# A change to a kernel

A Trainium2 kernel in raw Bass. Each change is traced through the code before it is run; then its result is given, and at the end why.

## The inputs

The reference program's inputs, by name, type and shape:

~~~text
L0_attn_x: float32 [2, 512, 256]
L0_attn_Wq: float32 [256, 256]
L0_attn_bq: float32 [256]
L0_attn_Wk: float32 [256, 256]
L0_attn_bk: float32 [256]
L0_attn_Wv: float32 [256, 256]
L0_attn_bv: float32 [256]
L0_ffn_gate_w: float32 [64, 256]
L0_ffn_w_gate_up: float32 [64, 352, 256]
L0_ffn_w_down: float32 [64, 256, 176]
L0_ffn_ws_gate_up: float32 [704, 256]
L0_ffn_ws_down: float32 [256, 352]
~~~

## The kernel

This version passes the check below. Parts that the changes do not touch are left out, as marked.

~~~python
from contextlib import ExitStack
import concourse.bass as bass
from concourse import mybir
P = 128
T, H = 1024, 256
NC = T // P
E, TOPK, F = 64, 6, 176
FS = 352
HEADS, D = 8, 32
HG = P // D
NG = H // P
SEQ_CHUNKS = 4
ROW = H + E
EXTRA = 2
TILES = E + EXTRA
RING = 16
TILE_BITS = 7
F1 = P
F2 = F - F1
W1C = 2 * 2 * F + H
ACC_ROWS = T + P
BIG = 3.0e38
UNCHOSEN = 4096.0
SKIP = 4096
C32 = {}
_at = 0
for _n, _w in (("ident", P), ("mask8", 8), ("padrow", 1), ("iota_e", E), ("iota_s", P), ("hmask", HG),
               ("gc", NG), ("bdmask", P), ("kscale", H), ("qscale", NG * P), ("decay", HEADS * P)):
    C32[_n] = (_at, _at + _w)
    _at += _w
C32W = _at
C32_LATE = C32["hmask"][0]
LATE = 4
AHEAD = 8
FIRST_LOADS = 12
WARM_UP = 14
PACE = 3
LOOP_PACE = 2
C16 = {}
_at = 0
for _n, _w in (("tri", P), ("ones", P), ("place", 240), ("tok", NC * E), ("tokc", NC)):
# ... lines 42 to 44 left out
def build(nc, x, wq, wkv, bq, bkv, gate, sgu, sdn, w1, w2, c32, c16, out):
    f32, f16, i32 = mybir.dt.float32, mybir.dt.float16, mybir.dt.int32
    ALU = mybir.AluOpType
    ACT = mybir.ActivationFunctionType
    AX = mybir.AxisListType.X
    table = nc.dram_tensor("table", [T, ROW], f32, kind="Internal").ap()
    acc = [nc.dram_tensor(f"acc{k}", [ACC_ROWS, H], f32, kind="Internal").ap() for k in range(2)]
    with ExitStack() as ctx:
        def sb(name, shape, dt=f32):
            return ctx.enter_context(nc.sbuf_tensor(name, shape, dt))
        def sem(name):
            return ctx.enter_context(nc.semaphore(name))
        k32 = sb("k32", [P, C32W])
        k16 = sb("k16", [P, C16W], f16)
        def c_32(n):
            return k32[:, C32[n][0]:C32[n][1]]
        def c_16(n):
            return k16[:, C16[n][0]:C16[n][1]]
        ident = c_32("ident")
        def slab(name, words):
            return sb(name, [P, words])
        def view(s, at, *dims, dt=f32):
            n = 1
            for d in dims:
                n *= d
            v = s[:, at:at + n * mybir.dt.size(dt) // 4]
            if dt != f32:
                v = v.bitcast(dt)
            names = "abcd"[:len(dims)]
            return v.rearrange(f"p ({' '.join(names)}) -> p {' '.join(names)}", **dict(zip(names, dims)))
# ... lines 75 to 79 left out
        qT = view(x_slab, 0, NG, T)
# ... lines 81 to 90 left out
        LG = NC * (E + 2)
        NE = NC * E
# ... lines 93 to 96 left out
        exm = view(route, 2 * LG + NE, NC, E)
        rank_i = sb("rank_i", [P, NE], i32)
        digits = slab("digits", AHEAD * ROW)
        qT_lo = view(digits, 0, NG, T)
        lo_i = view(digits, 0, NE, dt=i32)
        hi_i = view(digits, NE, NE, dt=i32)
        lo_h = view(digits, 2 * NE, NE, dt=f16)
# ... lines 104 to 106 left out
        state = view(route, 0, 2, NG, P)
# ... lines 108 to 134 left out
        with nc.sbuf_tensor("w1_ring", [P, RING * W1C], f32) as ring:
            w1_sb = view(ring, 0, RING, W1C)
        with nc.sbuf_tensor("first_slots", [P, FIRST_LOADS * W1C], f32), \
                nc.sbuf_tensor("xn_hi", [P, NG, T], f32) as xn_hi, nc.sbuf_tensor("xn_lo0", [P, T], f32) as xn_lo0:
            pass
        qsT = sb("qsT", [P, NG, T])
        kT_hi, kT_lo = sb("kT_hi", [P, NG, T]), sb("kT_lo", [P, NG, T])
        sact_hi, sact_lo = sb("sact_hi", [P, 3, T]), sb("sact_lo", [P, 3, T])
        qbd_hi, qbd_lo = sb("qbd_hi", [P, 2, HG, P]), sb("qbd_lo", [P, 2, HG, P])
        sdn_hi = sb("sdn_hi", [P, 3, H])
        slab("end_of_ring", RING * W1C - 3 * NG * T - 6 * T - 4 * HG * P - 3 * H)
        q_round = kT_lo
        with nc.sbuf_tensor("first_w2_slots", [P, FIRST_LOADS * H], f32), \
                nc.sbuf_tensor("wkv_lo", [P, NG, 2 * H], f32) as wkv_lo:
            pass
        w2_slab = slab("w2_slab", RING * H)
        w2_sb = view(w2_slab, 0, RING, H)[0:F2]
        ks = view(w2_slab, 0, NC, H)
        stmp = view(w2_slab, NC * H, 2, 512)
        pT = view(w2_slab, NC * H + 1024, 2, HG * P)
        gcol = sb("gcol", [P, AHEAD], i32)
        scol = sb("scol", [P, 8], i32)
        rows = view(digits, 0, AHEAD, ROW)
# ... lines 158 to 160 left out
        sdn_lo = xT_both[:, 0:3, :]
# ... lines 162 to 164 left out
        with nc.sbuf_tensor("xn_lo1", [P, T], f32) as xn_lo1:
# ... lines 166 to 168 left out
        kv = sb("kv", [P, NC, 2 * H])
        with nc.sbuf_tensor("one_hots", [P, 24 * NE // 2], f32) as hots:
            lo_hot = view(hots, 0, NC * 8, 16, 8, dt=f16)
            hi_hot = view(hots, 16 * NE // 2, 8, NC, E, dt=f16)
        with nc.sbuf_tensor("routed_sums", [P, 2 * NC * H], f32) as sums:
# ... lines 174 to 176 left out
        w_lo = view(w_split, 4 * 4 * F, 2, 4 * F)
        sgu_sb = sb("sgu_sb", [P, NG, 2 * FS])
        res = sb("res", [P, 2, H])
        ps = [ctx.enter_context(nc.psum_tensor(f"ps{b}", [P, 512], f32)) for b in range(8)]
        x_in = [sem(f"x_in{n}") for n in range(4)]
        ident_in = sem("ident_in")
        c16_in = sem("c16_in")
# ... lines 184 to 220 left out
        late_in = sem("late_in")
        acc_in, x_again_in = sem("acc_in"), sem("x_again_in")
        sgu_ps, stmp_sb = sem("sgu_ps"), sem("stmp_sb")
        kvb_ready, qs_ready, ks_ready = sem("kvb_ready"), sem("qs_ready"), sem("ks_ready")
        prod_sb, shi_sb, slo_sb = sem("prod_sb"), sem("shi_sb"), sem("slo_sb")
        q_rounded, q_low, sdn_hi_ready, sdn_lo_ready = (
            sem("q_rounded"), sem("q_low"), sem("sdn_hi_ready"), sem("sdn_lo_ready"))
        qhi_sb, qlo_sb = sem("qhi_sb"), sem("qlo_sb")
        kT_ps, kT_a, kT_v = sem("kT_ps"), sem("kT_a"), sem("kT_v")
        s_ps, p_sb = sem("s_ps"), sem("p_sb")
        o_ps, st_ps, st_sb = sem("o_ps"), sem("st_ps"), sem("st_sb")
        xab_ready, res_sb = sem("xab_ready"), sem("res_sb")
# ... lines 233 to 237 left out
        acc_v = [a.rearrange("(c p) h -> p c h", p=P) for a in acc]
        def rr(ap):
            return ap.bitcast(mybir.dt.float32r)
        def bc(ap, shape):
            return ap.unsqueeze(2).to_broadcast(shape)
        ov_steps = sem("ov_steps")
        LO_POOL = 3
        LISTED = (8, 12)
        def fetched_at(k):
            if k < RING - AHEAD:
                return k
            return k - LATE if RING - AHEAD <= k - LATE < RING + EXTRA - AHEAD else None
# ... lines 250 to 262 left out
            def load_expert(slot, e):
                sp.dma_start(w1_sb[:, slot, :], w1[e, :, :]).then_inc(w_in[slot], 16)
                sp.dma_start(w2_sb[:, slot, :], w2[e, :, :]).then_inc(w_in[slot], 16)
# ... lines 266 to 322 left out
        def _(pool):
# ... lines 324 to 332 left out
            G = nc.gpsimd
# ... lines 334 to 355 left out
            def gather(r):
                pool.indirect_dma_start(
                    out=rows[:, r, :], out_offset=None, in_=table,
                    in_offset=bass.IndirectOffsetOnAxis(ap=gcol[:, r:r + 1], axis=0),
                    bounds_check=T - 1, oob_is_err=False).then_inc(rows_in[r], 16)
            def scatter(k):
                pool.indirect_dma_start(
                    out=acc[k % 2], out_offset=bass.IndirectOffsetOnAxis(ap=scol[:, k % 8:k % 8 + 1], axis=0),
                    in_=y[:, k % 4, :], in_offset=None, compute_op=ALU.add).then_inc(acc_done[k % 2], 16)
# ... lines 365 to 367 left out
            def fetch(t, k):
                pool.wait_ge(gcol_ready, t + 2)
                pool.sem_inc(pool_waited, 1)
                gather(k % AHEAD)
            def store(t, k):
                pool.wait_ge(y_sb, t + 1)
                pool.wait_ge(scol_ready, t + 1)
                pool.wait_ge(acc_done[k % 2], (t - k) * 8 + 16 * (k // 2 + 1))
                pool.sem_inc(pool_waited, 1)
                scatter(k)
# ... lines 378 to 388 left out
            with pool.If(n_ov > 0):
                with pool.Fori(0, n_ov) as j:
                    pool.wait_ge(ov_idx_ready, j + 1)
                    pool.sem_inc(pool_waited, 1)
                    pool.indirect_dma_start(
                        out=rows[:, 0, :], out_offset=None, in_=table,
                        in_offset=bass.IndirectOffsetOnAxis(ap=ov_idx[:, 0:1], axis=0),
                        bounds_check=T - 1, oob_is_err=False).then_inc(ov_rows_in, 16)
                    pool.wait_ge(y_sb, j + (TILES + 1))
                    pool.wait_ge(acc_done[0], j * 16 + 16 * (TILES // 2 + 1))
# ... lines 399 to 401 left out
                        in_=y[:, 0, :], in_offset=None, compute_op=ALU.add).then_inc(acc_done[0], 16)
            pool.wait_ge(y_ps, n_ov + TILES)
            pool.sem_inc(pool_waited, 1)
            pool.wait_ge(q_rounded, 1)
            for g in range(NG):
                ins = G.tensor_tensor(qT_lo[:, g, :], qT[:, g, :], q_round[:, g, :], ALU.subtract)
                ins.then_inc(q_low, 1)
            pool.wait_ge(sdn_hi_ready, 2)
            G.tensor_tensor(rr(sdn_lo[:, 0:2, :]), sdn_sb[:, 0:2, :], sdn_hi[:, 0:2, :], ALU.subtract)\
                .then_inc(sdn_lo_ready, 1)
            last = FS - 2 * P
            G.tensor_tensor(rr(sdn_lo[0:last, 2, :]), sdn_sb[0:last, 2, :], sdn_hi[0:last, 2, :], ALU.subtract)\
                .then_inc(sdn_lo_ready, 1)
            pool.wait_ge(late_in, 32)
            pool.wait_ge(q_low, NG)
            def q_low_heads(u):
                c, g = u // 2, u % 2
                if u >= 2:
                    pool.wait_ge(s_ps, u - 1)
                G.tensor_tensor(rr(qbd_lo[:, u % 2, :, :]),
                                qT_lo[:, g, c * P:(c + 1) * P].unsqueeze(1).to_broadcast([P, HG, P]),
                                bc(c_32("hmask"), [P, HG, P]), ALU.mult).then_inc(qlo_sb, 1)
            def low_product(n):
                rows_n = P if n % 3 < 2 else last
                cols = slice((n // 3) * 512, (n // 3 + 1) * 512)
                pool.wait_ge(shi_sb, n + 1)
                G.tensor_tensor(rr(sact_lo[0:rows_n, n % 3, cols]), sprod[0:rows_n, n % 2, :],
                                sact_hi[0:rows_n, n % 3, cols], ALU.subtract).then_inc(slo_sb, 1)
            for n in range(5):
                low_product(n)
                if n in (1, 2):
                    q_low_heads(n - 1)
            for c in range(NC):
                if c < NC - 1:
                    q_low_heads(2 * c + 2)
                    q_low_heads(2 * c + 3)
                if c == 0:
                    low_product(5)
                    pool.wait_ge(acc_in, 32)
                    pool.wait_ge(x_again_in, 32)
                G.tensor_tensor(acc_sb[1][:, c, :], acc_sb[1][:, c, :], acc_sb[0][:, c, :], ALU.add)\
                    .then_inc(pool_step, 1)
                pool.wait_ge(pool_step, c + 1)
# ... lines 445 to 447 left out
        def _(act_e):
            act_e.wait_ge(var_ready, 1)
            nc.scalar.activation(rs[:, 1, :], rs[:, 0, :], ACT.Sqrt).then_inc(std_ready, 1)
            for n in range(2):
                act_e.wait_ge(xnT_ps, n + 1)
                nc.scalar.copy(xnT[:, 0, n * 512:(n + 1) * 512], ps[n][:]).then_inc(xnT_a, 1)
            for k, ready in enumerate((xnT_a, xnT_v)):
                act_e.wait_ge(ready, 2)
                nc.scalar.copy(rr(xn_hi[:, k, :]), xnT[:, k, :]).then_inc(xhi_ready, 1)
            act_e.wait_ge(wkv_in, 16)
            nc.scalar.copy(rr(wkv_hi), wkv_sb[:]).then_inc(wkv_hi_ready, 1)
            act_e.wait_ge(shifted_ready, 1)
            for c in range(NC):
# ... lines 461 to 474 left out
            def split_w(i, k):
                t = i * RING + k
                act_e.wait_ge(w_in[k % RING], i * 32 + 32 * (k // RING + 1))
                if not (isinstance(t, int) and t < 4):
                    act_e.wait_ge(gu_ps, t - 3)
                nc.scalar.copy(rr(w_hi[:, k % 4, :]), w1_sb[:, k % RING, 0:4 * F]).then_inc(whi_sb, 1)
            def evac_xT(t, k):
                act_e.wait_ge(xT_ps, t + 1)
                if not (isinstance(t, int) and t < 2):
                    act_e.wait_ge(gu_ps, t - 1)
                nc.scalar.copy(rr(xT[:, k % 2, :]), ps[k % 2][:, 0:H]).then_inc(xT_sb, 1)
            def silu(t, k):
                act_e.wait_ge(gu_ps, t + 1)
                if not (isinstance(t, int) and t < 2):
                    act_e.wait_ge(act_sb, t - 1)
                nc.scalar.activation(sg[:, k % 2, :], ps[2 + k % 2][:, 0:F], ACT.Silu).then_inc(sg_sb, 1)
            def evac_aT(t, k):
                act_e.wait_ge(aT_ps, t + 1)
                if not (isinstance(t, int) and t < 2):
                    act_e.wait_ge(y_ps, t - 1)
                nc.scalar.copy(aT[:, k % 2, :], ps[4 + k % 2][:, 0:2 * P]).then_inc(aT_sb, 1)
            def evac_y(t, k, first):
                act_e.wait_ge(y_ps, t + 1)
                if not first:
                    act_e.wait_ge(acc_done[k % 2], (t - k) * 8 + 16 * (k // 2))
                nc.scalar.copy(y[:, k % 4, :], ps[6 + k % 2][:, 0:H]).then_inc(y_sb, 1)
# ... lines 501 to 511 left out
            def expert_act(i, k, ahead=3):
                t = i * RING + k
                if not (isinstance(t, int) and t < 2):
                    evac_y(t - 2, k - 2, isinstance(t, int) and t < 6)
                if ahead >= 3:
                    split_w(i, k + 3)
                if ahead >= 1:
                    silu(t + 1, k + 1)
                if ahead >= 2:
                    evac_xT(t + 2, k)
                evac_aT(t, k)
# ... lines 523 to 533 left out
            with act_e.If(n_ov > 0):
                with act_e.Fori(0, n_ov) as j:
                    act_e.wait_ge(ov_w_in, j * 32 + 32)
                    nc.scalar.copy(rr(w_hi[:, 0, :]), w1_sb[:, 0, 0:4 * F]).then_inc(whi_sb, 1)
                    act_e.wait_ge(xT_ps, j + (TILES + 1))
                    nc.scalar.copy(rr(xT[:, 0, :]), ps[0][:, 0:H]).then_inc(xT_sb, 1)
                    act_e.wait_ge(gu_ps, j + (TILES + 1))
                    nc.scalar.activation(sg[:, 0, :], ps[2][:, 0:F], ACT.Silu).then_inc(sg_sb, 1)
                    act_e.wait_ge(aT_ps, j + (TILES + 1))
                    nc.scalar.copy(aT[:, 0, :], ps[4][:, 0:2 * P]).then_inc(aT_sb, 1)
                    act_e.wait_ge(y_ps, j + (TILES + 1))
                    act_e.wait_ge(acc_done[0], j * 16 + 16 * (TILES // 2 + 1))
                    nc.scalar.copy(y[:, 0, :], ps[6][:, 0:H]).then_inc(y_sb, 1)
            act_e.wait_ge(y_ps, n_ov + TILES)
            nc.scalar.copy(rr(q_round[:]), qT[:]).then_inc(q_rounded, 1)
            act_e.wait_ge(shared_in, 64)
            last = FS - 2 * P
            nc.scalar.copy(rr(sdn_hi[:, 0:2, :]), sdn_sb[:, 0:2, :]).then_inc(sdn_hi_ready, 1)
            nc.scalar.copy(rr(sdn_hi[0:last, 2, :]), sdn_sb[0:last, 2, :]).then_inc(sdn_hi_ready, 1)
            def high_product(n):
                rows_n = P if n % 3 < 2 else last
                act_e.wait_ge(prod_sb, n + 1)
                nc.scalar.copy(rr(sact_hi[0:rows_n, n % 3, (n // 3) * 512:(n // 3 + 1) * 512]),
                               sprod[0:rows_n, n % 2, :]).then_inc(shi_sb, 1)
            def q_high_heads(u):
                c, g = u // 2, u % 2
                if u >= 2:
                    act_e.wait_ge(s_ps, u - 1)
                for h in range(HG):
                    ins = nc.scalar.activation(rr(qbd_hi[:, u % 2, h, :]), qT[:, g, c * P:(c + 1) * P], ACT.Identity,
                                               scale=c_32("hmask")[:, h:h + 1])
                ins.then_inc(qhi_sb, 1)
            act_e.wait_ge(late_in, 32)
            for n in range(6):
                act_e.wait_ge(sgu_ps, n + 1)
                if n >= 2:
                    act_e.wait_ge(prod_sb, n - 1)
                rows_n = P if n % 3 < 2 else last
                nc.scalar.activation(stmp[0:rows_n, n % 2, :], ps[(n % 2) * 2][0:rows_n, :], ACT.Silu)\
                    .then_inc(stmp_sb, 1)
                if n >= 1:
                    high_product(n - 1)
                if n in (1, 2):
                    q_high_heads(n - 1)
                if n in (3, 4):
                    half = n - 3
                    act_e.wait_ge(kT_ps, half + 1)
                    for g in range(NG):
                        nc.scalar.copy(rr(kT_hi[:, g, half * 512:(half + 1) * 512]), ps[4 + 2 * g + half][:])\
                            .then_inc(kT_a, 1)
            for u in range(2, 2 * NC):
                q_high_heads(u)
                if u == 2:
                    high_product(5)
        @block.vector
        def _(dve):
            step = [0]
            def link(ins):
                step[0] += 1
                ins.then_inc(dve_step, 1)
                dve.wait_ge(dve_step, step[0])
            V = nc.vector
# ... lines 596 to 609 left out
            for c in range(NC):
                V.tensor_scalar(tab[:, c, 0:H], x_sb[:, c, :], mv[:, c, 0:1], rs[:, 2, c:c + 1],
                                ALU.subtract, ALU.mult).then_inc(xn_ready, 1)
            V.memset(lg[:, :, E:E + 2], BIG)
            V.memset(ov_ones[:], 1.0)
# ... lines 615 to 659 left out
            def indices(lst, tmp, g_out, s_out):
                V.tensor_scalar(tmp[0], lst, 0.0, float(SKIP + 1), ALU.is_equal, ALU.mult)
                link(V.tensor_scalar(tmp[1], lst, 0.0, c_32("padrow"), ALU.is_equal, ALU.mult))
                V.scalar_tensor_tensor(g_out, lst, -1.0, tmp[0], ALU.add, ALU.add)
                return V.scalar_tensor_tensor(s_out, lst, -1.0, tmp[1], ALU.add, ALU.add)
# ... lines 665 to 675 left out
            def gate_up(t, k, comb):
                dve.wait_ge(sg_sb, t + 1)
                if not (isinstance(t, int) and t < 2):
                    dve.wait_ge(aT_ps, t - 1)
                V.scalar_tensor_tensor(act[:, k % 2, 0:F], ps[2 + k % 2][:, F:2 * F], comb, sg[:, k % 2, :],
                                       ALU.mult, ALU.mult).then_inc(act_sb, 1)
            def w_low(t, k):
                dve.wait_ge(whi_sb, t + 1)
                if not (isinstance(t, int) and t < 2):
                    dve.wait_ge(gu_ps, t - 1)
                V.tensor_tensor(rr(w_lo[:, k % 2, :]), w1_sb[:, k % RING, 0:4 * F], w_hi[:, k % 4, :],
                                ALU.subtract).then_inc(wlo_sb, 1)
            def x_low(t, k):
                dve.wait_ge(xT_sb, t + 1)
                V.tensor_tensor(rr(xT_lo[:, k % 2, :]), ps[k % 2][:, 0:H], xT[:, k % 2, :], ALU.subtract)\
                    .then_inc(xlo_sb, 1)
            def extra_expert(n, chained):
                chained(V.tensor_scalar(ov_one[:, n, :], ov[:, 1, :], ov_j[:], None, ALU.is_gt))
                chained(V.scalar_tensor_tensor(ov_one[:, n, :], ov[:, 2, :], ov_j[:], ov_one[:, n, :],
                                               ALU.is_le, ALU.mult))
                chained(V.tensor_tensor(ov[:, 3, :], ov_one[:, n, :], c_32("iota_e"), ALU.mult))
                chained(V.tensor_reduce(ov_s[:, 0:1], ov[:, 3, :], AX, ALU.add))
                V.tensor_copy(ov_e[:, n:n + 1], ov_s[0:1, 0:1]).then_inc(ov_expert_ready, 1)
            def extra_base(n, chained):
                chained(V.tensor_tensor(ov[:, 3, :], ov_one[:, n, :], ov[:, 2, :], ALU.mult))
                chained(V.tensor_reduce(ov_s[:, 1:2], ov[:, 3, :], AX, ALU.add))
                chained(V.scalar_tensor_tensor(ov_first[:, n:n + 1], ov_s[:, 1:2], float(-P), ov_base[:],
                                               ALU.mult, ALU.add))
                V.tensor_scalar(ov_j[:], ov_j[:], 1.0, None, ALU.add)
                chained(V.tensor_scalar(ov_base[:], ov_base[:], float(P), None, ALU.add))
            def extra_select(n, chained):
                chained(V.tensor_tensor(ov_sel[:], rank_f[:].rearrange("p (c e) -> p c e", e=E),
                                        ov_one[:, n, :].unsqueeze(1).to_broadcast([P, NC, E]), ALU.mult))
            def extra_place(n, chained):
                chained(V.tensor_reduce(ov_rank[:], ov_sel[:], AX, ALU.add))
                chained(V.tensor_scalar(ov_adj[:], ov_rank[:], ov_first[:, n:n + 1], None, ALU.subtract))
            def hot_half(n):
                part, shape = slice(n * (NC // 2), (n + 1) * (NC // 2)), [P, NC // 2, P]
                return V.tensor_tensor(ov_hot[:, part, :], c_32("iota_s").unsqueeze(1).to_broadcast(shape),
                                       bc(ov_adj[:, part], shape), ALU.is_equal)
            def extra_hot(n, chained):
                hot_half(0)
            def extra_hot_rest(n, chained):
                hot_half(1).then_inc(ov_hot_ready, 1)
            def extra_weight(r, n, chained):
                chained(V.tensor_tensor(ov_comb[:], rows[:, r, H:ROW], ov_one[:, n, :], ALU.mult))
                chained(V.tensor_reduce(ov_s[:, 4:5], ov_comb[:], AX, ALU.add))
            def extra_indices(n, bank):
                dve.wait_ge(ov_list_ps, n + 1)
                lst = bank[:, H:H + 1]
                link(indices(lst, (ov_t[:, 0:1], ov_t[:, 1:2]), gidx[:, E + n:E + n + 1], sidx[:, E + n:E + n + 1]))
# ... lines 727 to 775 left out
                def olink(ins):
                    count[0] += 1
                    ins.then_inc(ov_steps, 1)
                    dve.wait_ge(ov_steps, j * OV_LINKS + count[0])
# ... lines 780 to 784 left out
                olink(V.tensor_scalar(ov_t[:, 1:2], lst, 0.0, c_32("padrow"), ALU.is_equal, ALU.mult))
# ... lines 786 to 797 left out
            OV_LINKS = 14
            with dve.If(n_ov > 0):
                with dve.Fori(0, n_ov) as j:
                    ov_body(j)
            dve.wait_ge(late_in, 32)
            def bias_kv(c):
                V.tensor_tensor(kv[:, c, :], kv[:, c, :], bkv_sb[:], ALU.add).then_inc(kvb_ready, 1)
            dve.wait_ge(kv_sb, NC)
            dve.wait_ge(q_sb, 4)
# ... lines 807 to 810 left out
            for n in range(6):
# ... lines 812 to 816 left out
                if n >= 2:
                    dve.wait_ge(slo_sb, n - 1)
                V.tensor_tensor(sprod[0:rows_n, n % 2, :], ps[(n % 2) * 2 + 1][0:rows_n, :], stmp[0:rows_n, n % 2, :],
                                ALU.mult).then_inc(prod_sb, 1)
                if n < 2:
                    for f in extra[4 + 2 * n:6 + 2 * n]:
                        f()
                    if n == 1:
                        dve.wait_ge(kvb_ready, NC)
                        for c in range(NC):
                            V.tensor_tensor(ks[:, c, :], kv[:, c, 0:H], c_32("kscale"), ALU.mult).then_inc(ks_ready, 1)
                elif n in (3, 4):
                    dve.wait_ge(q_low, NG)
                    half = n - 3
                    for g in range(NG):
                        dve.wait_ge(kT_a, NG * half + g + 1)
                        part = slice(half * 512, (half + 1) * 512)
                        V.tensor_tensor(rr(kT_lo[:, g, part]), ps[4 + 2 * g + half][:], kT_hi[:, g, part],
                                        ALU.subtract).then_inc(kT_v, 1)
                elif n == 2:
                    for g in range(NG):
                        V.tensor_tensor(qsT[:, g, :].rearrange("p (c i) -> p c i", i=P),
                                        qT[:, g, :].rearrange("p (c i) -> p c i", i=P),
                                        c_32("qscale")[:, g * P:(g + 1) * P].unsqueeze(1).to_broadcast([P, NC, P]),
                                        ALU.mult).then_inc(qs_ready, 1)
            n_state = 0
            for u in range(2 * NC):
                c, g = u // 2, u % 2
                dve.wait_ge(s_ps, u + 1)
                if u >= 2:
                    dve.wait_ge(o_ps, u - 1)
                V.tensor_tensor(pT[:, u % 2, :], ps[u % 2][:],
                                c_32("decay")[:, g * HG * P:(g + 1) * HG * P], ALU.mult).then_inc(p_sb, 1)
                if u >= 2 and u % 2 == 0:
                    finish = c - 1
                    dve.wait_ge(xab_ready, finish + 1)
                    dve.wait_ge(o_ps, 2 * (finish + 1))
                    if finish >= 2:
                        dve.wait_ge(out_done[finish % 2], 16 * (finish // 2))
                    V.tensor_tensor(res[:, finish % 2, :], ps[4 + finish % 2][:, 0:H], acc_sb[1][:, finish, :],
                                    ALU.add).then_inc(res_sb, 1)
                if c % SEQ_CHUNKS < SEQ_CHUNKS - 1:
                    m = c % SEQ_CHUNKS
                    n_state += 1
                    dve.wait_ge(st_ps, n_state)
                    if m == 0:
                        V.tensor_tensor(state[:, 0, g, :], ps[6 + n_state % 2][:, 0:P], c_32("bdmask"), ALU.mult)\
                            .then_inc(st_sb, 1)
                    else:
                        dve.wait_ge(st_sb, n_state - 1)
                        link(V.tensor_tensor(st_t[:], ps[6 + n_state % 2][:, 0:P], c_32("bdmask"), ALU.mult))
                        V.scalar_tensor_tensor(state[:, m % 2, g, :], state[:, (m - 1) % 2, g, :],
                                               c_32("gc")[:, g:g + 1], st_t[:], ALU.mult, ALU.add).then_inc(st_sb, 1)
            dve.wait_ge(xab_ready, NC)
            dve.wait_ge(o_ps, 2 * NC)
            dve.wait_ge(out_done[(NC - 1) % 2], 16 * ((NC - 1) // 2))
            V.tensor_tensor(res[:, (NC - 1) % 2, :], ps[4 + (NC - 1) % 2][:, 0:H], acc_sb[1][:, NC - 1, :],
                            ALU.add).then_inc(res_sb, 1)
        @block.tensor
        def _(pe):
# ... lines 877 to 897 left out
            def q_unit(m):
                g, n = m // 2, m % 2
                if m >= 2:
                    pe.wait_ge(q_sb, m - 1)
                for k in range(NG):
                    ins = mm(ps[m % 2][:], wq_sb[:, k, g * P:(g + 1) * P], xnT[:, k, n * 512:(n + 1) * 512],
                             start=(k == 0), stop=(k == NG - 1))
                ins.then_inc(q_ps, 1)
# ... lines 906 to 922 left out
            def kv_chunk(c):
                if c >= 4:
                    pe.wait_ge(kv_sb, c - 3)
                part = slice(c * P, (c + 1) * P)
                for k in range(NG):
                    passes = ((xn_hi[:, k, part], wkv_hi), (xn_lo[k][:, part], wkv_hi), (xn_hi[:, k, part], wkv_lo))
                    for n, (a, b) in enumerate(passes):
                        ins = mm(ps[c % 4][:], rr(a), rr(b[:, k, :]), start=(k == 0 and n == 0),
                                 stop=(k == NG - 1 and n == 2))
                ins.then_inc(kv_ps, 1)
# ... lines 933 to 948 left out
            def trans_x(t, k, rows_sem, rows_val, r):
                pe.wait_ge(rows_sem, rows_val)
                if not (isinstance(t, int) and t < 2):
                    pe.wait_ge(xlo_sb, t - 1)
                for h in range(NG):
                    ins = nc.tensor.transpose(ps[k % 2][:, h * P:(h + 1) * P], rows[:, r, h * P:(h + 1) * P], ident)
                ins.then_inc(xT_ps, 1)
# ... lines 956 to 969 left out
            def trans_act(t, k):
                pe.wait_ge(act_sb, t + 1)
                if not (isinstance(t, int) and t < 2):
                    pe.wait_ge(aT_sb, t - 1)
                for h in range(2):
                    ins = nc.tensor.transpose(ps[4 + k % 2][:, h * P:(h + 1) * P],
                                              act[:, k % 2, h * P:(h + 1) * P], ident)
                ins.then_inc(aT_ps, 1)
            def token_list(bank):
                for c in range(NC):
                    ins = mm(bank[:, H:H + 1], ov_hot[:, c, :], k16[:, C16["tokc"][0] + c:C16["tokc"][0] + c + 1],
                             start=(c == 0), stop=(c == NC - 1))
                ins.then_inc(ov_list_ps, 1)
            def down(t, k, slot, listed=None):
                if not (isinstance(t, int) and t < 2):
                    pe.wait_ge(y_sb, t - 1)
                if listed is not None:
                    pe.wait_ge(ov_hot_ready, listed + 1)
                    token_list(ps[6 + k % 2])
                pe.wait_ge(aT_sb, t + 1)
                mm(ps[6 + k % 2][:, 0:H], aT[:, k % 2, 0:P], w1_sb[:, slot, 4 * F:W1C], start=True, stop=False)
                mm(ps[6 + k % 2][:, 0:H], aT[0:F2, k % 2, P:2 * P], w2_sb[0:F2, slot, :],
                   start=False, stop=True).then_inc(y_ps, 1)
# ... lines 993 to 997 left out
            def expert_pe(i, k, ahead=2, first=False, listed=None):
                t = i * RING + k
                if ahead >= 1:
                    k1 = k + 1
                    gate_up(t + 1, k1, k1 % RING, w_in[k1 % RING], i * 32 + 32 * (k1 // RING + 1))
                if ahead >= 2:
                    k2 = k + 2
                    trans_x(t + 2, k2, rows_in[k2 % AHEAD], i * (16 * (RING // AHEAD)) + 16 * (k2 // AHEAD + 1),
                            k2 % AHEAD)
                trans_act(t, k)
                if not first:
                    down(t - 1, k - 1, (k - 1) % RING, listed)
# ... lines 1010 to 1030 left out
            for m in range(6):
                n, f = m // 3, m % 3
                fw = P if f < 2 else FS - 2 * P
                if m in (3, 4):
# ... lines 1035 to 1038 left out
                    for c in range(4 * half, 4 * half + 4):
                        for g in range(NG):
                            ins = nc.tensor.transpose(ps[4 + 2 * g + half][:, (c % 4) * P:(c % 4 + 1) * P],
                                                      kv[:, c, g * P:(g + 1) * P], ident)
                    ins.then_inc(kT_ps, 1)
                if m >= 2:
                    pe.wait_ge(prod_sb, m - 1)
                else:
                    pe.wait_ge(y_sb, TILES)
                for o in range(2):
                    for k in range(NG):
                        ins = mm(ps[(m % 2) * 2 + o][0:fw, :], sgu_sb[:, k, o * FS + f * P:o * FS + f * P + fw],
                                 xnT[:, k, n * 512:(n + 1) * 512], start=(k == 0), stop=(k == NG - 1))
                ins.then_inc(sgu_ps, 1)
            def scores(u):
                c, g = u // 2, u % 2
                if u >= 2:
                    pe.wait_ge(p_sb, u - 1)
                else:
                    pe.wait_ge(prod_sb, 5)
                pe.wait_ge(qhi_sb, u + 1)
                pe.wait_ge(qlo_sb, u + 1)
                passes = ((kT_hi, qbd_hi), (kT_lo, qbd_hi), (kT_hi, qbd_lo))
                for n, (a, b) in enumerate(passes):
                    ins = mm(ps[u % 2][:], rr(a[:, g, c * P:(c + 1) * P]),
                             rr(b[:, u % 2, :, :].rearrange("p h i -> p (h i)")), start=(n == 0), stop=(n == 2))
                ins.then_inc(s_ps, 1)
            pe.wait_ge(kT_a, 2 * NG)
            pe.wait_ge(kT_v, 2 * NG)
            pe.wait_ge(qs_ready, NG)
            pe.wait_ge(ks_ready, NC)
            scores(0)
            n_state = 0
            for u in range(2 * NC):
                c, g, m = u // 2, u % 2, (u // 2) % SEQ_CHUNKS
                bank = ps[4 + c % 2]
                if u + 1 < 2 * NC:
                    scores(u + 1)
                if m < SEQ_CHUNKS - 1:
                    n_state += 1
                    if n_state >= 3:
                        pe.wait_ge(st_sb, n_state - 2)
                    mm(ps[6 + n_state % 2][:, 0:P], ks[:, c, g * P:(g + 1) * P], kv[:, c, H + g * P:H + (g + 1) * P],
                       start=True, stop=True).then_inc(st_ps, 1)
                if g == 0:
                    if c == 0:
                        pe.wait_ge(sdn_lo_ready, 2)
                    if c % 4 == 0:
                        pe.wait_ge(slo_sb, 3 if c < 4 else 6)
                    if c >= 2:
                        pe.wait_ge(res_sb, c - 1)
                    for f in range(3):
                        fw = P if f < 2 else FS - 2 * P
                        for n, (a, b) in enumerate(((sact_hi, sdn_hi), (sact_lo, sdn_hi), (sact_hi, sdn_lo))):
                            mm(bank[:, 0:H], rr(a[0:fw, f, c * P:(c + 1) * P]), rr(b[0:fw, f, :]),
                               start=(f == 0 and n == 0), stop=False)
                if m > 0:
                    pe.wait_ge(st_sb, (c // SEQ_CHUNKS) * 2 * (SEQ_CHUNKS - 1) + 2 * (m - 1) + g + 1)
                    mm(bank[:, g * P:(g + 1) * P], qsT[:, g, c * P:(c + 1) * P], state[:, (m - 1) % 2, g, :],
                       start=False, stop=False)
                pe.wait_ge(p_sb, u + 1)
                for h in range(HG):
                    at = g * P + h * D
                    ins = mm(bank[:, at:at + D], pT[:, u % 2, h * P:(h + 1) * P], kv[:, c, H + at:H + at + D],
                             start=False, stop=(h == HG - 1 and g == 1))
                ins.then_inc(o_ps, 1)
def _constants():
    import numpy as np
    p = np.arange(P)
    betas = np.linspace(np.log2(1.0 / 32.0), np.log2(1.0 / 512.0), HEADS).astype(np.float32)
    g = (np.float32(1.0) - np.exp2(betas).astype(np.float32)).astype(np.float64)
    a = {}
    a["ident"] = np.eye(P)
    a["mask8"] = (p[:, None] % 8 == np.arange(8)[None, :])
    a["padrow"] = (T + 1 + p)[:, None]
    a["iota_e"] = np.tile(np.arange(E), (P, 1))
    a["iota_s"] = np.tile(np.arange(P), (P, 1))
    a["hmask"] = (p[:, None] // D == np.arange(HG)[None, :])
    head = np.arange(NG)[None, :] * HG + p[:, None] // D
    a["gc"] = g[head] ** P
    a["bdmask"] = (p[:, None] // D == p[None, :] // D)
    a["kscale"] = g[np.arange(H)[None, :] // D] ** (P - 1 - p)[:, None]
    a["qscale"] = (g[head][:, :, None] ** (p + 1)[None, None, :]).reshape(P, NG * P)
    diff = p[None, None, :] - p[:, None, None]
    a["decay"] = np.where(diff >= 0, g[None, :, None] ** np.maximum(diff, 0), 0.0).reshape(P, HEADS * P)
    c32 = np.concatenate([np.asarray(a[n], np.float32) for n in C32], 1)
    b = {}
    b["tri"] = (p[:, None] < p[None, :])
    b["ones"] = np.ones((P, P))
    b["place"] = (np.arange(240)[None, :] - 112 == p[:, None] // 8)
    tok = np.arange(NC)[None, :] * P + p[:, None] + 1
    b["tok"] = np.repeat(tok, E, axis=1)
    b["tokc"] = tok
    c16 = np.concatenate([np.asarray(b[n], np.float16) for n in C16], 1)
    return c32, c16
def kernel(**inputs):
# ... lines 1135 to 1138 left out
    def halves(w):
        return np.ascontiguousarray(w.reshape(NG, P, -1).transpose(1, 0, 2))
# ... lines 1141 to 1158 left out
    args = [nc.dram_tensor(f"in_{n}", a.shape, mybir.dt.from_np(a.dtype), kind="ExternalInput").ap()
            for n, a in arrays.items()]
    out = nc.dram_tensor("out", (T, H), mybir.dt.float32, kind="ExternalOutput").ap()
# ... lines 1162 to 1165 left out
~~~

## The check

Each version is built for the chip and then run in the instruction-level simulator with its race detector on. The run must end, and the outputs must be finite and agree with the reference within bounds. A version can fail by a data race, a semaphore race, a deadlock, NaN or inf, wrong values, a read of memory that it has not written, or a refusal by the build. The simulator fills memory that was never written with NaN and refuses most reads of bytes that still belong to an earlier tile.

## Change 1, to the kernel above

~~~diff
--- before.py
+++ after.py
@@ -24,12 +24,11 @@
 SKIP = 4096
 C32 = {}
 _at = 0
-for _n, _w in (("ident", P), ("mask8", 8), ("padrow", 1), ("iota_e", E), ("iota_s", P), ("hmask", HG),
-               ("gc", NG), ("bdmask", P), ("kscale", H), ("qscale", NG * P), ("decay", HEADS * P)):
+for _n, _w in (("ident", P), ("mask8", 8), ("padrow", 1), ("iota_e", E), ("iota_s", P), ("gc", NG), ("bdmask", P), ("kscale", H), ("qscale", NG * P), ("decay", HEADS * P)):
     C32[_n] = (_at, _at + _w)
     _at += _w
 C32W = _at
-C32_LATE = C32["hmask"][0]
+C32_LATE = C32["gc"][0]
 LATE = 4
 AHEAD = 8
 FIRST_LOADS = 12
@@ -97,7 +96,6 @@
         exm = view(route, 2 * LG + NE, NC, E)
         rank_i = sb("rank_i", [P, NE], i32)
         digits = slab("digits", AHEAD * ROW)
-        qT_lo = view(digits, 0, NG, T)
         lo_i = view(digits, 0, NE, dt=i32)
         hi_i = view(digits, NE, NE, dt=i32)
         lo_h = view(digits, 2 * NE, NE, dt=f16)
@@ -138,12 +136,10 @@
                 nc.sbuf_tensor("xn_hi", [P, NG, T], f32) as xn_hi, nc.sbuf_tensor("xn_lo0", [P, T], f32) as xn_lo0:
             pass
         qsT = sb("qsT", [P, NG, T])
-        kT_hi, kT_lo = sb("kT_hi", [P, NG, T]), sb("kT_lo", [P, NG, T])
+        kT = sb("kT", [P, NG, T])
         sact_hi, sact_lo = sb("sact_hi", [P, 3, T]), sb("sact_lo", [P, 3, T])
-        qbd_hi, qbd_lo = sb("qbd_hi", [P, 2, HG, P]), sb("qbd_lo", [P, 2, HG, P])
         sdn_hi = sb("sdn_hi", [P, 3, H])
-        slab("end_of_ring", RING * W1C - 3 * NG * T - 6 * T - 4 * HG * P - 3 * H)
-        q_round = kT_lo
+        slab("end_of_ring", RING * W1C - 2 * NG * T - 6 * T - 3 * H)
         with nc.sbuf_tensor("first_w2_slots", [P, FIRST_LOADS * H], f32), \
                 nc.sbuf_tensor("wkv_lo", [P, NG, 2 * H], f32) as wkv_lo:
             pass
@@ -177,7 +173,8 @@
         w_lo = view(w_split, 4 * 4 * F, 2, 4 * F)
         sgu_sb = sb("sgu_sb", [P, NG, 2 * FS])
         res = sb("res", [P, 2, H])
-        ps = [ctx.enter_context(nc.psum_tensor(f"ps{b}", [P, 512], f32)) for b in range(8)]
+        banks = ctx.enter_context(nc.psum_tensor("ps", [P, 8, 512], f32))
+        ps = [banks[:, b, :] for b in range(8)]
         x_in = [sem(f"x_in{n}") for n in range(4)]
         ident_in = sem("ident_in")
         c16_in = sem("c16_in")
@@ -223,9 +220,7 @@
         sgu_ps, stmp_sb = sem("sgu_ps"), sem("stmp_sb")
         kvb_ready, qs_ready, ks_ready = sem("kvb_ready"), sem("qs_ready"), sem("ks_ready")
         prod_sb, shi_sb, slo_sb = sem("prod_sb"), sem("shi_sb"), sem("slo_sb")
-        q_rounded, q_low, sdn_hi_ready, sdn_lo_ready = (
-            sem("q_rounded"), sem("q_low"), sem("sdn_hi_ready"), sem("sdn_lo_ready"))
-        qhi_sb, qlo_sb = sem("qhi_sb"), sem("qlo_sb")
+        sdn_hi_ready, sdn_lo_ready = sem("sdn_hi_ready"), sem("sdn_lo_ready")
         kT_ps, kT_a, kT_v = sem("kT_ps"), sem("kT_a"), sem("kT_v")
         s_ps, p_sb = sem("s_ps"), sem("p_sb")
         o_ps, st_ps, st_sb = sem("o_ps"), sem("st_ps"), sem("st_sb")
@@ -402,43 +397,23 @@
                         in_=y[:, 0, :], in_offset=None, compute_op=ALU.add).then_inc(acc_done[0], 16)
             pool.wait_ge(y_ps, n_ov + TILES)
             pool.sem_inc(pool_waited, 1)
-            pool.wait_ge(q_rounded, 1)
-            for g in range(NG):
-                ins = G.tensor_tensor(qT_lo[:, g, :], qT[:, g, :], q_round[:, g, :], ALU.subtract)
-                ins.then_inc(q_low, 1)
             pool.wait_ge(sdn_hi_ready, 2)
             G.tensor_tensor(rr(sdn_lo[:, 0:2, :]), sdn_sb[:, 0:2, :], sdn_hi[:, 0:2, :], ALU.subtract)\
                 .then_inc(sdn_lo_ready, 1)
             last = FS - 2 * P
             G.tensor_tensor(rr(sdn_lo[0:last, 2, :]), sdn_sb[0:last, 2, :], sdn_hi[0:last, 2, :], ALU.subtract)\
                 .then_inc(sdn_lo_ready, 1)
-            pool.wait_ge(late_in, 32)
-            pool.wait_ge(q_low, NG)
-            def q_low_heads(u):
-                c, g = u // 2, u % 2
-                if u >= 2:
-                    pool.wait_ge(s_ps, u - 1)
-                G.tensor_tensor(rr(qbd_lo[:, u % 2, :, :]),
-                                qT_lo[:, g, c * P:(c + 1) * P].unsqueeze(1).to_broadcast([P, HG, P]),
-                                bc(c_32("hmask"), [P, HG, P]), ALU.mult).then_inc(qlo_sb, 1)
             def low_product(n):
                 rows_n = P if n % 3 < 2 else last
                 cols = slice((n // 3) * 512, (n // 3 + 1) * 512)
                 pool.wait_ge(shi_sb, n + 1)
                 G.tensor_tensor(rr(sact_lo[0:rows_n, n % 3, cols]), sprod[0:rows_n, n % 2, :],
                                 sact_hi[0:rows_n, n % 3, cols], ALU.subtract).then_inc(slo_sb, 1)
-            for n in range(5):
+            for n in range(6):
                 low_product(n)
-                if n in (1, 2):
-                    q_low_heads(n - 1)
+            pool.wait_ge(acc_in, 32)
+            pool.wait_ge(x_again_in, 32)
             for c in range(NC):
-                if c < NC - 1:
-                    q_low_heads(2 * c + 2)
-                    q_low_heads(2 * c + 3)
-                if c == 0:
-                    low_product(5)
-                    pool.wait_ge(acc_in, 32)
-                    pool.wait_ge(x_again_in, 32)
                 G.tensor_tensor(acc_sb[1][:, c, :], acc_sb[1][:, c, :], acc_sb[0][:, c, :], ALU.add)\
                     .then_inc(pool_step, 1)
                 pool.wait_ge(pool_step, c + 1)
@@ -545,7 +520,6 @@
                     act_e.wait_ge(acc_done[0], j * 16 + 16 * (TILES // 2 + 1))
                     nc.scalar.copy(y[:, 0, :], ps[6][:, 0:H]).then_inc(y_sb, 1)
             act_e.wait_ge(y_ps, n_ov + TILES)
-            nc.scalar.copy(rr(q_round[:]), qT[:]).then_inc(q_rounded, 1)
             act_e.wait_ge(shared_in, 64)
             last = FS - 2 * P
             nc.scalar.copy(rr(sdn_hi[:, 0:2, :]), sdn_sb[:, 0:2, :]).then_inc(sdn_hi_ready, 1)
@@ -555,15 +529,6 @@
                 act_e.wait_ge(prod_sb, n + 1)
                 nc.scalar.copy(rr(sact_hi[0:rows_n, n % 3, (n // 3) * 512:(n // 3 + 1) * 512]),
                                sprod[0:rows_n, n % 2, :]).then_inc(shi_sb, 1)
-            def q_high_heads(u):
-                c, g = u // 2, u % 2
-                if u >= 2:
-                    act_e.wait_ge(s_ps, u - 1)
-                for h in range(HG):
-                    ins = nc.scalar.activation(rr(qbd_hi[:, u % 2, h, :]), qT[:, g, c * P:(c + 1) * P], ACT.Identity,
-                                               scale=c_32("hmask")[:, h:h + 1])
-                ins.then_inc(qhi_sb, 1)
-            act_e.wait_ge(late_in, 32)
             for n in range(6):
                 act_e.wait_ge(sgu_ps, n + 1)
                 if n >= 2:
@@ -573,18 +538,11 @@
                     .then_inc(stmp_sb, 1)
                 if n >= 1:
                     high_product(n - 1)
-                if n in (1, 2):
-                    q_high_heads(n - 1)
                 if n in (3, 4):
                     half = n - 3
                     act_e.wait_ge(kT_ps, half + 1)
-                    for g in range(NG):
-                        nc.scalar.copy(rr(kT_hi[:, g, half * 512:(half + 1) * 512]), ps[4 + 2 * g + half][:])\
-                            .then_inc(kT_a, 1)
-            for u in range(2, 2 * NC):
-                q_high_heads(u)
-                if u == 2:
-                    high_product(5)
+                    nc.scalar.copy(kT[:, 0, half * 512:(half + 1) * 512], ps[4 + half][:]).then_inc(kT_a, 1)
+            high_product(5)
         @block.vector
         def _(dve):
             step = [0]
@@ -826,13 +784,9 @@
                         for c in range(NC):
                             V.tensor_tensor(ks[:, c, :], kv[:, c, 0:H], c_32("kscale"), ALU.mult).then_inc(ks_ready, 1)
                 elif n in (3, 4):
-                    dve.wait_ge(q_low, NG)
                     half = n - 3
-                    for g in range(NG):
-                        dve.wait_ge(kT_a, NG * half + g + 1)
-                        part = slice(half * 512, (half + 1) * 512)
-                        V.tensor_tensor(rr(kT_lo[:, g, part]), ps[4 + 2 * g + half][:], kT_hi[:, g, part],
-                                        ALU.subtract).then_inc(kT_v, 1)
+                    dve.wait_ge(kT_ps, half + 1)
+                    V.tensor_copy(kT[:, 1, half * 512:(half + 1) * 512], ps[6 + half][:]).then_inc(kT_v, 1)
                 elif n == 2:
                     for g in range(NG):
                         V.tensor_tensor(qsT[:, g, :].rearrange("p (c i) -> p c i", i=P),
@@ -845,8 +799,10 @@
                 dve.wait_ge(s_ps, u + 1)
                 if u >= 2:
                     dve.wait_ge(o_ps, u - 1)
-                V.tensor_tensor(pT[:, u % 2, :], ps[u % 2][:],
-                                c_32("decay")[:, g * HG * P:(g + 1) * HG * P], ALU.mult).then_inc(p_sb, 1)
+                at = (u % 4) * P
+                V.tensor_tensor(pT[:, u % 2, :].rearrange("p (h i) -> p h i", i=P), banks[:, 0:HG, at:at + P],
+                                c_32("decay")[:, g * HG * P:(g + 1) * HG * P].rearrange("p (h i) -> p h i", i=P),
+                                ALU.mult).then_inc(p_sb, 1)
                 if u >= 2 and u % 2 == 0:
                     finish = c - 1
                     dve.wait_ge(xab_ready, finish + 1)
@@ -1050,30 +1006,28 @@
                         ins = mm(ps[(m % 2) * 2 + o][0:fw, :], sgu_sb[:, k, o * FS + f * P:o * FS + f * P + fw],
                                  xnT[:, k, n * 512:(n + 1) * 512], start=(k == 0), stop=(k == NG - 1))
                 ins.then_inc(sgu_ps, 1)
-            def scores(u):
-                c, g = u // 2, u % 2
-                if u >= 2:
-                    pe.wait_ge(p_sb, u - 1)
-                else:
-                    pe.wait_ge(prod_sb, 5)
-                pe.wait_ge(qhi_sb, u + 1)
-                pe.wait_ge(qlo_sb, u + 1)
-                passes = ((kT_hi, qbd_hi), (kT_lo, qbd_hi), (kT_hi, qbd_lo))
-                for n, (a, b) in enumerate(passes):
-                    ins = mm(ps[u % 2][:], rr(a[:, g, c * P:(c + 1) * P]),
-                             rr(b[:, u % 2, :, :].rearrange("p h i -> p (h i)")), start=(n == 0), stop=(n == 2))
-                ins.then_inc(s_ps, 1)
-            pe.wait_ge(kT_a, 2 * NG)
-            pe.wait_ge(kT_v, 2 * NG)
+            def scores(c):
+                if c >= 2:
+                    pe.wait_ge(p_sb, 2 * c - 2)
+                for g in range(NG):
+                    at = ((2 * c + g) % 4) * P
+                    for h in range(HG):
+                        rows_h = slice(h * D, (h + 1) * D)
+                        ins = mm(ps[h][:, at:at + P], kT[rows_h, g, c * P:(c + 1) * P],
+                                 qT[rows_h, g, c * P:(c + 1) * P], start=True, stop=True)
+                    ins.then_inc(s_ps, 1)
+            pe.wait_ge(kT_a, 2)
+            pe.wait_ge(kT_v, 2)
             pe.wait_ge(qs_ready, NG)
             pe.wait_ge(ks_ready, NC)
+            pe.wait_ge(prod_sb, 6)
             scores(0)
             n_state = 0
             for u in range(2 * NC):
                 c, g, m = u // 2, u % 2, (u // 2) % SEQ_CHUNKS
                 bank = ps[4 + c % 2]
-                if u + 1 < 2 * NC:
-                    scores(u + 1)
+                if g == 0 and c + 1 < NC:
+                    scores(c + 1)
                 if m < SEQ_CHUNKS - 1:
                     n_state += 1
                     if n_state >= 3:
@@ -1113,7 +1067,6 @@
     a["padrow"] = (T + 1 + p)[:, None]
     a["iota_e"] = np.tile(np.arange(E), (P, 1))
     a["iota_s"] = np.tile(np.arange(P), (P, 1))
-    a["hmask"] = (p[:, None] // D == np.arange(HG)[None, :])
     head = np.arange(NG)[None, :] * HG + p[:, None] // D
     a["gc"] = g[head] ** P
     a["bdmask"] = (p[:, None] // D == p[None, :] // D)
~~~

### Trace

1. Hunks in order.
   - `C32`: `hmask` goes and `C32_LATE` becomes the offset of `gc`.
   - `qT_lo` over `digits` goes.
   - `kT_hi`/`kT_lo` become one `kT`. `qbd_hi`, `qbd_lo` and `q_round` go, and the `end_of_ring` length changes.
   - PSUM: eight tensors become `banks` [P, 8, 512], with `ps` as views of it.
   - Semaphores `q_rounded`, `q_low`, `qhi_sb` and `qlo_sb` go.
   - Pool: the q split goes, with the waits on `q_rounded`, `late_in`, `q_low` and `s_ps`. Six low products run, then the acc adds.
   - ACT: the rounding, the head masks and the waits on `late_in` and `s_ps` go. One `kT` copy is made per half from bank 4 + half.
   - DVE: a copy per half from bank 6 + half. `pT` reads four banks.
   - PE: `scores(c)` makes eight matmuls with K = 32 into banks 0-3, now behind `prod_sb` 6.
   - Constants: the `hmask` row goes.

2. Constants. Does the early/late split still cover what is read? The order is now ident, mask8, padrow, iota_e, iota_s, gc and onwards, so everything from `gc` is late, as before. The array is built with `for n in C32`, so widths and data agree. The only printed ACT and Pool readers of late columns were the `hmask` ones, and both are gone. DVE keeps `dve.wait_ge(late_in, 32)` for kscale, qscale, decay, gc and bdmask.

3. Space of the ring. The tensors after `w1_ring` now take qsT 2048 + kT 2048 + sact 6·1024 + sdn_hi 768 words, and `end_of_ring` is `RING * W1C - 2 * NG * T - 6 * T - 3 * H`, with 2·NG·T = 4096. The total is again RING·W1C = 15360, so nothing behind it moves. Could a shifted tensor be written while expert weights are still read? sdn_hi is written after ACT's `y_ps >= n_ov + TILES`. sact and kT follow sgu or kT transposes, which PE issues after its expert work. qsT is written by DVE after its own overflow loop and product 2. The weights are finished with in every case.

4. `kT` producers. PE's retained loop writes `ps[4 + 2 * g + half]`: half 0 gives banks 4 (g = 0) and 6 (g = 1), half 1 gives 5 and 7. ACT waits `kT_ps >= half + 1` and copies `ps[4 + half]`; DVE waits the same and copies `ps[6 + half]`. Those are the right g, and the two engines use different banks. Each semaphore gets 2, and PE waits 2 and 2 before `scores(0)` and before banks 4-7 are used again.

5. Product pipeline without the q work: can it stop? DVE product 5 waits `slo_sb >= 4`, which is Pool `low_product(3)`, which needs `shi_sb` 4. That comes from `high_product(3)`, issued by ACT in trip n = 4 after its kT copy. PE's `kT_ps` 2 comes at m = 4, before sgu 4, so ACT reaches it. `high_product(5)` follows the loop and `low_product(5)` follows it. `prod_sb` 6 is met by DVE n = 5 and does not depend on scores. There is no cycle.

6. Pool's acc adds. They keep `acc_in >= 32` and `x_again_in >= 32` in front of the first add; the dropped `s_ps` waits guarded only `qbd_lo`. Lines of the sync queue are left out, so when acc is loaded cannot be read here.

7. Operands of the new matmuls. Head h uses `kT[h*32:(h+1)*32, ...]` and the same rows of `qT`; start partitions 0, 32, 64 and 96 are legal row tiles. Each output is [128, 128] fp32. The Trainium skill (PSUM page) says different row tiles must not write one bank together: here tile h writes only bank h, for both g. `start=True` clears bits and not data, and each result is a single matmul, so the neighbouring quarter keeps its values. The `mm` helper is left out.

8. Values. `pT` is [P, h, i] from bank h, columns `(u % 4) * P`, against decay of the same shape; PE later reads `pT[:, u % 2, h * P:(h + 1) * P]`. Unit u = 2c + g writes `at = ((2 * c + g) % 4) * P`, which is the same quarter. Unsplit fp32 products replace the split sum, so finite results would agree.

9. Quarter reuse. `scores(2)` overwrites quarters 0 and 1, last used by u = 0 and 1, and waits `p_sb >= 2`. `scores(3)` waits 4 for u = 2 and 3. `scores(7)` waits 12, covering u = 10 and 11 in quarters 2 and 3. By address, no unread element is overwritten.

10. Is that enough by bank? In the earlier version unit u used bank `u % 2` alone and the next writer of that bank waited `p_sb >= u - 1`, so PE and DVE never shared one. Now every unit spans banks 0-3. First trip: `scores(0)` writes g = 0 into columns 0-127 of banks 0-3, and its h = 3 matmul raises `s_ps` to 1. PE goes straight on to g = 1, columns 128-255 of the same banks, with no wait between. DVE's `dve.wait_ge(s_ps, 1)` passes, and it reads `banks[:, 0:HG, 0:128]` over all partitions. Nothing orders that read with the four g = 1 writes.

11. The same happens later. At u = 0 PE calls `scores(1)`, which has no wait because c < 2, and writes columns 256-511 of banks 0-3 while DVE may read u = 0. At u = 4, `scores(3)` waits only `p_sb >= 4`, while u = 4 in quarter 0 may still be read. At u = 12, `scores(7)` waits 12 while u = 12 and 13 are unread. Every chunk pairs a PE write with a DVE read in one bank and quadrant.

12. Do disjoint columns excuse it? The Trainium skill (PSUM page) says collisions go by bank and 32-partition quadrant, disjoint columns included, and that PE writing against a VectorE access raises an error with colliding reads returning wrong data. All 128 partitions are touched on both sides, so quadrants give no escape. The finding stands, provided the detector judges by bank and not by element.

13. A printed counter-sign: in `down`, `token_list` writes column H of bank 6 + k % 2, then the down matmuls use columns 0:H, while `extra_indices` reads column H after `ov_list_ps`. The code placing that DVE read is left out, so whether the passing kernel tolerates such sharing stays open.

14. Remaining cycles. `scores(c + 1)` at u = 2c needs `p_sb` 2c, which DVE supplies from scores already issued and outputs of earlier units. No deadlock shows.

15. Weighing. Buffers, counts, values and space hold. The one fault is the unordered PE writes and DVE reads in banks 0-3, begun in `scores(0)` between g = 0 and g = 1 and met in each chunk. The forecast is a PSUM bank conflict reported as a race. The doubt is whether disjoint columns are let through.

Verdict before the run: it fails with a data race (chance of passing: 37 in 100).

### Result

The version failed with a data race.

~~~text
PsumBankConflict: PSUM bank conflict (core 0): DVE READ(ps) and the earlier PE WRITE(ps) both use PSUM bank 0, partitions 0-31, and nothing orders them: the earlier instruction is PE instruction #1051 and engine DVE is only synchronized with PE instructions through #1042.
Prior Instruction I-4213 :  PE Matmult out=[dt.float32@ps_set+384:[[4096, 128], [1, 128]]] in=[dt.float32@x_slab_set+1152:[[2048, 32], [1, 128]], dt.float32@kT_set+1152:[[2048, 32], [1, 128]]] start_tensor_calc=True stop_tensor_calc=True tile_size=(32, 128) tile_position=(0, 0) 
Current Instruction I-2831 : DVE TensorTensor wait:S[s_ps]>=1 out=[dt.float32@w2_slab_set+3072:[[4096, 128], [1, 512]]] in=[dt.float32@ps_set:[[4096, 128], [512, 4], [1, 128]], dt.float32@k32_set+971:[[1995, 128], [1, 512]]] op=AluOpType.mult  update:S[p_sb]++1
~~~

## Trying a fix

Steps 10 and 11 found it. PE #1051 is `scores(1)`, g = 1, h = 0, at `ps_set+384`; DVE, reading unit 0 in bank 0 and ordered only through #1042, had `s_ps` 1. Both units must be written before DVE reads, and both read before `scores` writes again.

~~~diff
--- before.py
+++ after.py
@@ -797,5 +797,5 @@
             for u in range(2 * NC):
                 c, g = u // 2, u % 2
-                dve.wait_ge(s_ps, u + 1)
+                dve.wait_ge(s_ps, 2 * c + 2)
                 if u >= 2:
                     dve.wait_ge(o_ps, u - 1)
@@ -1008,6 +1008,6 @@
                 ins.then_inc(sgu_ps, 1)
             def scores(c):
-                if c >= 2:
-                    pe.wait_ge(p_sb, 2 * c - 2)
+                if c >= 1:
+                    pe.wait_ge(p_sb, 2 * c)
                 for g in range(NG):
                     at = ((2 * c + g) % 4) * P
@@ -1027,5 +1027,5 @@
                 c, g, m = u // 2, u % 2, (u // 2) % SEQ_CHUNKS
                 bank = ps[4 + c % 2]
-                if g == 0 and c + 1 < NC:
+                if g == 1 and c + 1 < NC:
                     scores(c + 1)
                 if m < SEQ_CHUNKS - 1:
~~~

PE and DVE now take turns on banks 0-3 by chunk. The new risk is a cycle: DVE needs `st_ps` of unit 2c before it reads unit 2c + 1. Calling `scores(c + 1)` at g = 1 puts that state matmul first, so `p_sb` 2c + 2 can arrive. Counts stay at two per chunk. What remains is a second fault hidden behind this one, likely in left-out sync or PE lines. Chance of passing: 84 in 100.

The patched version passed the check.

The pass confirms the order of PE and DVE in banks 0-3; the patched version was not run on a chip. It is a cure. Given up is the overlap of `scores(c + 1)` with DVE's reads of chunk c. "Both units must be written" is too strong: PE could also wait between units. "DVE needs `st_ps` of unit 2c" is false for c = 3 and 7. The fault feared in left-out lines was a guess, and none showed.

## Why change 1 failed

The deciding rule is on the Trainium skill's PSUM page: conflicts go by bank and 32-partition quadrant, disjoint columns included. Before the change, unit u had bank `u % 2` to itself, and the next writer of that bank waited for its `p_sb`. A chip can be harmed too: where the two accesses overlap in time, the collision raises an error and colliding reads mostly get wrong data.

The trace in hindsight. Steps 10 to 12 decided it. The message's pair is the one in step 11; the g = 1 writes of `scores(0)` in step 10 are equally unordered.

Step 10 has one false count: "the next writer of that bank waited `p_sb >= u - 1`". With u the unit using the bank, the next writer is unit u + 2, and it waited `p_sb` u + 1. Step 5 has one order wrong: in ACT's trip n = 4, `high_product(n - 1)` stands before that trip's kT copy, not after it, so `high_product(3)` follows only the copy of trip n = 3. That makes the `slo_sb` chain of product 5 wait for less, and the finding of no cycle stands.

The first result settles step 12's doubt: disjoint columns are not let through. The patched version's pass supports steps 4, 7 and 8 and the conclusion of step 5, since the patch leaves their lines alone. Step 14 held for the old place of the call. With the stronger `p_sb` wait, a call at g = 0 would have closed a cycle through `st_ps`, which the move to g = 1 avoids. Steps 6, 7 and 13 touched left-out lines: the acc loads, `mm`, and the place of the DVE read of column H.

To carry over. When a change spreads one result over several PSUM banks and separates successive results by columns, check for each bank and 32-partition quadrant that the semaphore releasing the reader follows every write there that is not made to wait for the read, and that the next write there, in any column, waits for the read.
